# Per-tile interleaving of value projection, probability transposes and output accumulation in the SELF and CROSS groups, with matching reordering on the Tensor, Scalar and Vector engines

A Trainium2 kernel in raw Bass, reviewed for correctness before it was run.

## The reference

~~~python
import numpy as np
import jax
import jax.numpy as jnp
def _softmax(x, axis=-1):
    return jax.nn.softmax(x, axis=axis)
def _gelu(x):
    return jax.nn.gelu(x, approximate=True)
def _silu(x):
    return jax.nn.silu(x)
def _sigmoid(x):
    return jax.nn.sigmoid(x)
def _layernorm(x, axis=-1, eps=1e-05):
    m = jnp.mean(x, axis=axis, keepdims=True)
    v = jnp.var(x, axis=axis, keepdims=True)
    return (x - m) / jnp.sqrt(v + eps)
def _scatter_add(tgt, idx, src, axis=0):
    return tgt.at[idx].add(src)
def _segment_sum(src, seg, n):
    return jax.ops.segment_sum(src, seg, n)
kernel_name = 'mk_xattn_seq_d2_seqx_r8_9d7c83'
def setup_inputs(seed: int=0):
    np.random.seed(seed)
    _w = jnp.asarray
    def _rec_inputs():
        import jax
        import jax.numpy as jnp
        _rk = jax.random.key(seed)
        x = 7.22e-05 + 1 * jax.random.normal(jax.random.fold_in(_rk, 1), (32, 64, 128), jnp.float32)
        _lenS = 64 - jax.random.randint(jax.random.fold_in(_rk, 7), (32,), 0, max(1, 64 // 4) + 1, jnp.int32)
        _lenS2 = 64 - jax.random.randint(jax.random.fold_in(_rk, 8), (32,), 0, max(1, 64 // 4) + 1, jnp.int32)
        _ctx_768P = jax.random.normal(jax.random.fold_in(_rk, 11), (32, 16, 96), jnp.float32)
        _ctx_768c = jax.random.dirichlet(jax.random.fold_in(_rk, 511), 0.3 * jnp.ones((16,), jnp.float32), (32, 64))
        _ctx_768t = jnp.einsum('bsk,bkd->bsd', _ctx_768c, _ctx_768P)
        _ctx_768t = _ctx_768t * jax.lax.rsqrt(jnp.mean(jnp.square(_ctx_768t)) + 1e-12) * 0.953939
        ctx_768 = 0.000651243 + 0.998673 * (_ctx_768t + 0.3 * jax.random.normal(jax.random.fold_in(_rk, 611), (32, 64, 96), jnp.float32))
        return (x, ctx_768)
    x, ctx_768 = _rec_inputs()
    def _L0_xattn_setup():
        import jax, jax.numpy as jnp
        import numpy as np
        HEADS = 16
        D_HEAD = 64
        EPS = 1e-05
        def _ln(x, g, b):
            m = jnp.mean(x, axis=-1, keepdims=True)
            v = jnp.var(x, axis=-1, keepdims=True)
            return (x - m) * jax.lax.rsqrt(v + EPS) * g + b
        def _attn(xq, xc, Wq, Wk, Wv, Wo, bo):
            B, N, _ = xq.shape
            S = xc.shape[1]
            q = (xq @ Wq).reshape(B, N, HEADS, D_HEAD)
            k = (xc @ Wk).reshape(B, S, HEADS, D_HEAD)
            v = (xc @ Wv).reshape(B, S, HEADS, D_HEAD)
            scale = D_HEAD ** (-0.5)
            scores = jnp.einsum('bnhd,bshd->bhns', q, k) * scale
            attn = jax.nn.softmax(scores, axis=-1)
            out = jnp.einsum('bhns,bshd->bnhd', attn, v).reshape(B, N, HEADS * D_HEAD)
            return out @ Wo + bo
        def _geglu_ff(x, Wp, bp, Wf, bf):
            h = x @ Wp + bp
            a, gate = jnp.split(h, 2, axis=-1)
            return a * jax.nn.gelu(gate, approximate=False) @ Wf + bf
        key = jax.random.key(seed)
        ks = jax.random.split(key, 16)
        dim, ctx, inner, ffin = (128, 96, HEADS * D_HEAD, 4 * 128)
        def w(k, i, o):
            return jax.random.normal(k, (i, o), jnp.float32) * i ** (-0.5)
        inp = {'x': jax.random.normal(ks[0], (4, 256, dim), jnp.float32), 'context': jax.random.normal(ks[1], (4, 77, ctx), jnp.float32), 'Wq1': w(ks[2], dim, inner), 'Wk1': w(ks[3], dim, inner), 'Wv1': w(ks[4], dim, inner), 'Wo1': w(ks[5], inner, dim), 'bo1': jnp.zeros((dim,), jnp.float32), 'Wq2': w(ks[6], dim, inner), 'Wk2': w(ks[7], ctx, inner), 'Wv2': w(ks[8], ctx, inner), 'Wo2': w(ks[9], inner, dim), 'bo2': jnp.zeros((dim,), jnp.float32), 'Wp': w(ks[10], dim, 2 * ffin), 'bp': jnp.zeros((2 * ffin,), jnp.float32), 'Wf': w(ks[11], ffin, dim), 'bf': jnp.zeros((dim,), jnp.float32), 'g1': jnp.ones((dim,), jnp.float32), 'b1': jnp.zeros((dim,), jnp.float32), 'g2': jnp.ones((dim,), jnp.float32), 'b2': jnp.zeros((dim,), jnp.float32), 'g3': jnp.ones((dim,), jnp.float32), 'b3': jnp.zeros((dim,), jnp.float32)}
        return inp
    _L0_xattn_all = _L0_xattn_setup()
    _L0_xattn_in = {k: v for k, v in _L0_xattn_all.items() if k in ('Wq1', 'Wk1', 'Wv1', 'Wo1', 'bo1', 'Wq2', 'Wk2', 'Wv2', 'Wo2', 'bo2', 'Wp', 'bp', 'Wf', 'bf', 'g1', 'b1', 'g2', 'b2', 'g3', 'b3')}
    del _L0_xattn_all
    def _L1_xattn_setup():
        import jax, jax.numpy as jnp
        import numpy as np
        LATENT = 128
        TEXT = 96
        HEADS = 16
        HEAD_DIM = LATENT // HEADS
        SCALE = HEAD_DIM ** (-0.5)
        LN_EPS = 1e-05
        key = jax.random.key(seed)
        ks = jax.random.split(key, 16)
        B, Tx, Txf = (4, 512, 32)
        def lin(k, fan_in, fan_out):
            bound = 1.0 / np.sqrt(fan_in)
            kw, kb = jax.random.split(k)
            W = jax.random.uniform(kw, (fan_in, fan_out), jnp.float32, -bound, bound)
            b = jax.random.uniform(kb, (fan_out,), jnp.float32, -bound, bound)
            return (W, b)
        Wq, bq = lin(ks[0], LATENT, LATENT)
        Wk, bk = lin(ks[1], TEXT, LATENT)
        Wv, bv = lin(ks[2], TEXT, LATENT)
        Wo, bo = lin(ks[3], LATENT, LATENT)
        W1, b1 = lin(ks[4], LATENT, 4 * LATENT)
        W2, b2 = lin(ks[5], 4 * LATENT, LATENT)
        return {'x': jax.random.normal(ks[6], (B, Tx, LATENT), jnp.float32), 'xf': jax.random.normal(ks[7], (B, Txf, TEXT), jnp.float32), 'Wq': Wq, 'bq': bq, 'Wk': Wk, 'bk': bk, 'Wv': Wv, 'bv': bv, 'Wo': Wo, 'bo': bo, 'ln_g': jnp.ones((LATENT,), jnp.float32), 'ln_b': jnp.zeros((LATENT,), jnp.float32), 'W1': W1, 'b1': b1, 'W2': W2, 'b2': b2}
    _L1_xattn_all = _L1_xattn_setup()
    _L1_xattn_in = {k: v for k, v in _L1_xattn_all.items() if k in ('Wq', 'bq', 'Wk', 'bk', 'Wv', 'bv', 'Wo', 'bo', 'ln_g', 'ln_b', 'W1', 'b1', 'W2', 'b2')}
    del _L1_xattn_all
    return {'x': x, 'ctx_768': ctx_768, 'L0_xattn_Wq1': _L0_xattn_in['Wq1'], 'L0_xattn_Wk1': _L0_xattn_in['Wk1'], 'L0_xattn_Wv1': _L0_xattn_in['Wv1'], 'L0_xattn_Wo1': _L0_xattn_in['Wo1'], 'L0_xattn_bo1': _L0_xattn_in['bo1'], 'L0_xattn_Wq2': _L0_xattn_in['Wq2'], 'L0_xattn_Wk2': _L0_xattn_in['Wk2'], 'L0_xattn_Wv2': _L0_xattn_in['Wv2'], 'L0_xattn_Wo2': _L0_xattn_in['Wo2'], 'L0_xattn_bo2': _L0_xattn_in['bo2'], 'L0_xattn_Wp': _L0_xattn_in['Wp'], 'L0_xattn_bp': _L0_xattn_in['bp'], 'L0_xattn_Wf': _L0_xattn_in['Wf'], 'L0_xattn_bf': _L0_xattn_in['bf'], 'L0_xattn_g1': _L0_xattn_in['g1'], 'L0_xattn_b1': _L0_xattn_in['b1'], 'L0_xattn_g2': _L0_xattn_in['g2'], 'L0_xattn_b2': _L0_xattn_in['b2'], 'L0_xattn_g3': _L0_xattn_in['g3'], 'L0_xattn_b3': _L0_xattn_in['b3'], 'L1_xattn_Wq': _L1_xattn_in['Wq'], 'L1_xattn_bq': _L1_xattn_in['bq'], 'L1_xattn_Wk': _L1_xattn_in['Wk'], 'L1_xattn_bk': _L1_xattn_in['bk'], 'L1_xattn_Wv': _L1_xattn_in['Wv'], 'L1_xattn_bv': _L1_xattn_in['bv'], 'L1_xattn_Wo': _L1_xattn_in['Wo'], 'L1_xattn_bo': _L1_xattn_in['bo'], 'L1_xattn_ln_g': _L1_xattn_in['ln_g'], 'L1_xattn_ln_b': _L1_xattn_in['ln_b'], 'L1_xattn_W1': _L1_xattn_in['W1'], 'L1_xattn_b1': _L1_xattn_in['b1'], 'L1_xattn_W2': _L1_xattn_in['W2'], 'L1_xattn_b2': _L1_xattn_in['b2']}
def reference(x, ctx_768, L0_xattn_Wq1, L0_xattn_Wk1, L0_xattn_Wv1, L0_xattn_Wo1, L0_xattn_bo1, L0_xattn_Wq2, L0_xattn_Wk2, L0_xattn_Wv2, L0_xattn_Wo2, L0_xattn_bo2, L0_xattn_Wp, L0_xattn_bp, L0_xattn_Wf, L0_xattn_bf, L0_xattn_g1, L0_xattn_b1, L0_xattn_g2, L0_xattn_b2, L0_xattn_g3, L0_xattn_b3, L1_xattn_Wq, L1_xattn_bq, L1_xattn_Wk, L1_xattn_bk, L1_xattn_Wv, L1_xattn_bv, L1_xattn_Wo, L1_xattn_bo, L1_xattn_ln_g, L1_xattn_ln_b, L1_xattn_W1, L1_xattn_b1, L1_xattn_W2, L1_xattn_b2):
    import jax
    import jax.numpy as jnp
    def _L0_xattn_ref(x, context, Wq1, Wk1, Wv1, Wo1, bo1, Wq2, Wk2, Wv2, Wo2, bo2, Wp, bp, Wf, bf, g1, b1, g2, b2, g3, b3):
        import jax, jax.numpy as jnp
        import numpy as np
        HEADS = 16
        D_HEAD = 64
        EPS = 1e-05
        def _ln(x, g, b):
            m = jnp.mean(x, axis=-1, keepdims=True)
            v = jnp.var(x, axis=-1, keepdims=True)
            return (x - m) * jax.lax.rsqrt(v + EPS) * g + b
        def _attn(xq, xc, Wq, Wk, Wv, Wo, bo):
            B, N, _ = xq.shape
            S = xc.shape[1]
            q = (xq @ Wq).reshape(B, N, HEADS, D_HEAD)
            k = (xc @ Wk).reshape(B, S, HEADS, D_HEAD)
            v = (xc @ Wv).reshape(B, S, HEADS, D_HEAD)
            scale = D_HEAD ** (-0.5)
            scores = jnp.einsum('bnhd,bshd->bhns', q, k) * scale
            attn = jax.nn.softmax(scores, axis=-1)
            out = jnp.einsum('bhns,bshd->bnhd', attn, v).reshape(B, N, HEADS * D_HEAD)
            return out @ Wo + bo
        def _geglu_ff(x, Wp, bp, Wf, bf):
            h = x @ Wp + bp
            a, gate = jnp.split(h, 2, axis=-1)
            return a * jax.nn.gelu(gate, approximate=False) @ Wf + bf
        x = _attn(_ln(x, g1, b1), _ln(x, g1, b1), Wq1, Wk1, Wv1, Wo1, bo1) + x
        x = _attn(_ln(x, g2, b2), context, Wq2, Wk2, Wv2, Wo2, bo2) + x
        x = _geglu_ff(_ln(x, g3, b3), Wp, bp, Wf, bf) + x
        return x
    def _L1_xattn_ref(x, xf, Wq, bq, Wk, bk, Wv, bv, Wo, bo, ln_g, ln_b, W1, b1, W2, b2):
        import jax, jax.numpy as jnp
        import numpy as np
        LATENT = 128
        TEXT = 96
        HEADS = 16
        HEAD_DIM = LATENT // HEADS
        SCALE = HEAD_DIM ** (-0.5)
        LN_EPS = 1e-05
        B, Tx, D = x.shape
        Txf = xf.shape[1]
        q = (x @ Wq + bq).reshape(B, Tx, HEADS, HEAD_DIM).transpose(0, 2, 1, 3)
        k = (xf @ Wk + bk).reshape(B, Txf, HEADS, HEAD_DIM).transpose(0, 2, 1, 3)
        v = (xf @ Wv + bv).reshape(B, Txf, HEADS, HEAD_DIM).transpose(0, 2, 1, 3)
        scores = jnp.einsum('bhqd,bhkd->bhqk', q * SCALE, k)
        probs = jax.nn.softmax(scores, axis=-1)
        attn = jnp.einsum('bhqk,bhkd->bhqd', probs, v)
        out = attn.transpose(0, 2, 1, 3).reshape(B, Tx, D)
        out = out @ Wo + bo
        mu = jnp.mean(out, axis=-1, keepdims=True)
        var = jnp.var(out, axis=-1, keepdims=True)
        h = (out - mu) * jax.lax.rsqrt(var + LN_EPS) * ln_g + ln_b
        h = jax.nn.gelu(h @ W1 + b1, approximate=False)
        ffn = h @ W2 + b2
        out = out + ffn
        return x + out
    x = _L0_xattn_ref(x, ctx_768, L0_xattn_Wq1, L0_xattn_Wk1, L0_xattn_Wv1, L0_xattn_Wo1, L0_xattn_bo1, L0_xattn_Wq2, L0_xattn_Wk2, L0_xattn_Wv2, L0_xattn_Wo2, L0_xattn_bo2, L0_xattn_Wp, L0_xattn_bp, L0_xattn_Wf, L0_xattn_bf, L0_xattn_g1, L0_xattn_b1, L0_xattn_g2, L0_xattn_b2, L0_xattn_g3, L0_xattn_b3)
    x = _L1_xattn_ref(x, ctx_768, L1_xattn_Wq, L1_xattn_bq, L1_xattn_Wk, L1_xattn_bk, L1_xattn_Wv, L1_xattn_bv, L1_xattn_Wo, L1_xattn_bo, L1_xattn_ln_g, L1_xattn_ln_b, L1_xattn_W1, L1_xattn_b1, L1_xattn_W2, L1_xattn_b2)
    return x
_drawn_inputs = setup_inputs
def setup_inputs(seed=0):
    import zlib
    import numpy as np
    out = dict(_drawn_inputs(seed))
    spreads = {'L0_xattn_bo1': (0.0, 0.1),
     'L0_xattn_bo2': (0.0, 0.1),
     'L0_xattn_bp': (0.0, 0.1),
     'L0_xattn_bf': (0.0, 0.1),
     'L0_xattn_g1': (1.0, 0.2),
     'L0_xattn_b1': (0.0, 0.1),
     'L0_xattn_g2': (1.0, 0.2),
     'L0_xattn_b2': (0.0, 0.364),
     'L0_xattn_g3': (1.0, 0.2),
     'L0_xattn_b3': (0.0, 0.1),
     'L1_xattn_ln_g': (1.0, 0.2),
     'L1_xattn_ln_b': (0.0, 0.5)}
    factors = {'L1_xattn_bq': 26.188, 'L1_xattn_bk': 64.0, 'L1_xattn_b1': 4.459, 'L1_xattn_b2': 3.097}
    for name, (base, spread) in spreads.items():
        noise = np.random.default_rng([zlib.crc32(name.encode()), seed]).standard_normal(out[name].shape)
        drawn = base * np.exp(spread * noise) if base else spread * noise
        out[name] = jnp.asarray(drawn.astype(out[name].dtype))
    for name, factor in factors.items():
        out[name] = (out[name] * factor).astype(out[name].dtype)
    return out
~~~

## The kernel before

This version passed the check below.

Parts that the change does not touch are left out, as marked.

~~~python
import concourse.bass as bass
from concourse import mybir
from contextlib import ExitStack
F32 = mybir.dt.float32
F32R = mybir.dt.float32r
ACT = mybir.ActivationFunctionType
ALU = mybir.AluOpType
AX = mybir.AxisListType
B, N, D, C = 32, 64, 128, 96
H, DH = 16, 64
H1 = D // H
FF = 4 * D
EPS = 1e-5
ROWS = 128
TILES = B * N // ROWS
T = 2
GB = T * ROWS // N
GR = T * ROWS
GROUPS = TILES // T
PAIRS = H // 2
BANK = 512
SELF, CROSS, GEGLU, CROSS2, FFN = range(5)
PHASES = 5
WITH_CTX = (CROSS, CROSS2)
K_BY_DVE = (3, 4)
Z_BY_ACT = (0, 1, 2)
# ... lines 27 to 53 left out
class Counts:
    def __init__(self):
# ... lines 56 to 61 left out
        for p in range(PHASES):
            for g in range(GROUPS):
                self.group(p, g)
    def tick(self, name, key, n=1):
        self.total[name] = self.total.get(name, 0) + n
        self.value[(name, *key)] = self.total[name]
    def use(self, kind, p, g, i=0):
        self.tick("full", (kind, p, g, i))
        for name, n in zip(("act", "dve"), copiers("up1" if kind == "up" and p == FFN else kind, i)):
# ... lines 71 to 76 left out
    def x(self, p, g):
        if p != CROSS2:
            for name in ("stats", "mean", "rstd", "biased"):
                self.tick(name, (p, g))
            if p == FFN:
                self.tick("summed2", (p, g))
        self.tick("normed", (p, g))
        if p != CROSS2:
            self.tick("high", (p, g))
            self.tick("rest", (p, g))
        if p in WITH_CTX:
            self.tick(f"ctx{g % 2}", (p, g), 16)
            self.tick("ctx_turned", (p, g))
        self.use("x", p, g)
    def p(self, p, g):
        for kind, n in {SELF: [("k", 8)], CROSS: [("k", 8)], CROSS2: [("qk", 1), ("v", 1)]}.get(p, [("up", 4)]):
            for i in range(n):
                self.use(kind, p, g, i)
                if kind == "up" and p == GEGLU:
                    self.tick("gelu", (p, g, i))
        if p == CROSS2:
            for t in range(T):
                self.tick("masked", (p, g, t))
    def group(self, p, g):
        self.start[("act", p, g)] = self.total["act"]
        self.start[("dve", p, g)] = self.total["dve"]
        self.start[("uses", p, g)] = len(self.uses)
        one, two = Step(p, g).ahead(1), Step(p, g).ahead(2)
        if p in (SELF, CROSS):
            for t in range(T):
                self.softmax(p, g, t)
            if one.phase != GEGLU:
                self.p(one.phase, one.first)
            for i in range(8):
                self.use("z", p, g, i)
            if one.phase == GEGLU:
                self.p(one.phase, one.first)
            for t in range(T):
                self.turned(p, g, t)
            self.x(two.phase, two.first)
            self.tick("out0", (p, g))
            self.use("out1", p, g)
        elif p == CROSS2:
            if one.phase == CROSS2:
                self.p(one.phase, one.first)
            self.softmax(p, g, 1)
            if g > 0:
                self.finish(p, g - 1)
            self.turned(p, g, 0)
            if one.phase == CROSS2:
                self.x(two.phase, two.first)
            self.tick("out0", (p, g))
            self.turned(p, g, 1)
            if one.phase == CROSS2:
                self.softmax(one.phase, one.first, 0)
            self.use("out1", p, g)
            for t in range(T):
                self.tick("norm", (p, g, t))
            if one.phase != CROSS2:
                self.x(two.phase, two.first)
                self.p(one.phase, one.first)
                self.finish(p, g)
        else:
            if one:
                self.p(one.phase, one.first)
            if two:
                self.x(two.phase, two.first)
            self.use("down", p, g)
            if one and one.phase == CROSS2:
                self.softmax(one.phase, one.first, 0)
    def softmax(self, p, g, t):
        for name in ("scores", "max", "shifted", "exp"):
            self.tick(name, (p, g, t))
        if p != CROSS2:
            for name in ("sums", "recip", "probs"):
                self.tick(name, (p, g, t))
    def turned(self, p, g, t):
        for c in range(2):
            self.tick("turned", (p, g, t, c))
# ... lines 156 to 177 left out
def attention_blocks(nc, w, out):
    cnt = Counts()
    ctx = ExitStack()
    with ctx:
        def sb(name, shape, dt=F32):
            return ctx.enter_context(nc.sbuf_tensor(name, shape, dt))
        def ps(name, shape):
            return ctx.enter_context(nc.psum_tensor(name, shape, F32))
        def sem(name):
            return ctx.enter_context(nc.semaphore(name))
# ... lines 188 to 234 left out
        BIAS = 100
        FIRST_VECTORS = {G1: "L0_xattn_g1", B1_: "L0_xattn_b1", BIAS + BO1: "L0_xattn_bo1"}
        VECTORS = {G2: "L0_xattn_g2", B2_: "L0_xattn_b2", G3: "L0_xattn_g3", B3_: "L0_xattn_b3", G4: "L1_xattn_ln_g",
# ... lines 238 to 310 left out
        def key_copy(s, i):
            bank = stage[cnt.bank("k", s, i)]
            return (kt[:, :, 2 * i:2 * i + 2, :].rearrange("p b h n -> p h b n"),
                    bank[:, :].rearrange("p (h b n) -> p h b n", h=2, b=GB))
        def value_copy(s, i, b):
            t, e, c = i // 4, i // 2 % 2, i % 2
            bank = stage[cnt.bank("z", s, i)]
# ... lines 318 to 321 left out
        def _(sp):
# ... lines 323 to 365 left out
            def store(step):
                sp.wait_ge(dve, cnt.at("dve", step, kind="down"))
                sp.dma_start(o[:, bass.ds(step.at(T), T), :],
                             row_slice(rows2, step, 0, T).rearrange("p (t d) -> p t d", d=D)).then_inc(stored, 16)
# ... lines 370 to 376 left out
        def _(pe):
# ... lines 378 to 380 left out
            def wait_stage(n, group):
                if group is not None:
                    into = n - cnt.start[("uses", group.phase, group.first)]
                    if into == 2:
                        pe.wait_ge(dve, cnt.start_of("dve", group))
                    if into < 3:
                        return
# ... lines 388 to 392 left out
                if a:
                    pe.wait_ge(act, cnt.at("act", Step(p, g, turn, turns), i, kind=kind))
                if v:
                    pe.wait_ge(dve, cnt.at("dve", Step(p, g, turn, turns), i, kind=kind))
            def three(dst, weights, moving, start=True):
                (wh, wr), (mh, mr) = weights, moving
# ... lines 399 to 401 left out
            def fold(p):
                s0 = Step(p, 0)
                for m, key in enumerate("kqv"):
                    k = C if p == CROSS and key != "q" else D
                    pe.wait_ge(loaded_w[p][key], 16)
                    for c in range(2):
                        n, bank = stage_for("wt", s0, 2 * m + c)
# ... lines 409 to 413 left out
                        last.then_inc(full, 1)
                pe.wait_ge(act, cnt.at("act", s0, 4, kind="wt"))
                pe.wait_ge(dve, cnt.at("dve", s0, 5, kind="wt"))
                k = kdim[p]
                for i in range(4):
# ... lines 419 to 425 left out
                    last.then_inc(full, 1)
                pe.wait_ge(loaded_w[p]["o"], 16)
                for i in range(4):
                    c, e = divmod(i, 2)
# ... lines 430 to 437 left out
            def x_step(s, group):
                n, bank = stage_for("x", s)
                wait_stage(n, group)
                pe.wait_ge(normed, cnt.at("normed", s))
                if s.phase in WITH_CTX:
                    pe.wait_ge(ctx_loaded[s.parity], cnt.at(f"ctx{s.parity}", s))
                    for t in range(T):
                        last = nc.tensor.transpose(bank[0:C, GR + t * ROWS:GR + (t + 1) * ROWS],
# ... lines 446 to 450 left out
            def p_step(s, group):
                par = s.parity
                if s.phase != CROSS2:
                    pe.wait_ge(rest, cnt.at("rest", s))
                if s.phase in (SELF, CROSS):
                    k = kdim[s.phase]
                    if s.phase == SELF and group is None:
                        pe.wait_ge(act, cnt.at("act", Step(SELF, 0), 3, kind="fb"))
                        pe.wait_ge(dve, cnt.at("dve", Step(SELF, 0), 3, kind="fb"))
                    for i in range(8):
                        n, bank = stage_for("k", s, i)
# ... lines 462 to 479 left out
                else:
                    if s.turn is None and s.first == 0:
                        pe.wait_ge(rest_w, 1 if s.phase == GEGLU else 2)
                    for i in range(4):
                        n, bank = stage_for("up", s, i)
                        wait_stage(n, group)
                        if s.phase == GEGLU:
                            three(bank[:, 0:GR], [m[:, i * 128:(i + 1) * 128] for m in wp_s], [m[:, :] for m in src[par]])
                            last = three(bank[:, GR:2 * GR], [m[:, FF + i * 128:FF + (i + 1) * 128] for m in wp_s],
                                         [m[:, :] for m in src[par]])
                        else:
                            last = three(bank[:, 0:GR], [m[:, i * 128:(i + 1) * 128] for m in w1_s],
                                         [m[:, :] for m in src[par]])
                        last.then_inc(full, 1)
            def scores_step(s, t):
                if s.phase == CROSS2:
                    pe.wait_ge(masked, cnt.at("masked", s, t))
                stat = (qT if s.phase == CROSS2 else xT)[s.parity]
                for c in range(2):
                    for b in range(2):
                        last = nc.tensor.matmul(scp[64 * b:64 * b + 64, 2 * t + c, :],
                                                stat[:, (2 * t + b) * N:(2 * t + b + 1) * N],
                                                kt[:, 2 * t + b, 8 * c:8 * c + 8, :], start=True, stop=True)
                last.then_inc(scores, 1)
            def z_step(s):
                k = kdim[s.phase]
                for i in range(8):
                    t, e, c = i // 4, i // 2 % 2, i % 2
                    n, bank = stage_for("z", s, i)
                    wait_stage(n, s)
                    last = three(bank[:, :], [m[0:k, t * ROWS:(t + 1) * ROWS] for m in src[s.parity]],
                                 [m[0:k, e, 4 * c:4 * c + 4, :] for m in fold_b[s.phase]])
                    last.then_inc(full, 1)
            def turn_step(s, t):
                if s.phase == CROSS2:
                    pe.wait_ge(exped, cnt.at("exp", s, t))
                else:
                    pe.wait_ge(probs, cnt.at("probs", s, t))
                for c in range(2):
                    for q in range(4):
                        a = 4 * c + q
                        last = nc.tensor.transpose(scp[:, 2 * t + c, q * 128:(q + 1) * 128],
                                                   pr[t][:, a * 128:(a + 1) * 128], ident[:, :])
                    last.then_inc(turned, 1)
            def out_step(s, t):
                if t == 0:
                    bank, done = out0p, out0
                else:
                    n, bank = stage_for("out1", s)
                    wait_stage(n, s)
                    done = full
                pe.wait_ge(pt_act, cnt.at("pt_act", s, t))
                if s.phase != CROSS2:
                    pe.wait_ge(pt_dve, cnt.at("pt_dve", s, t))
                if s.phase != CROSS2 and t == 0:
                    pe.wait_ge(act, cnt.at("act", s, 7, kind="z"))
                    pe.wait_ge(dve, cnt.at("dve", s, 7, kind="z"))
                for a in range(PAIRS):
                    for b in range(2):
                        if s.phase == CROSS2:
                            v = 2 * (H1 + 1)
                            last = nc.tensor.matmul(bank[64 * b:64 * b + 64, a * v:(a + 1) * v],
                                                    pt[t][:, a, 64 * b:64 * b + 64],
                                                    vb[s.parity][:, 2 * t + b, a, :], start=True, stop=True)
                        else:
                            last = nc.tensor.matmul(bank[64 * b:64 * b + 64, 0:D], pt[t][:, a, 64 * b:64 * b + 64],
                                                    zt[:, 2 * t + b, a, :], start=(a == 0), stop=(a == PAIRS - 1))
                last.then_inc(done, 1)
            def at_step(s, group):
                n, bank = stage_for("at", s)
                wait_stage(n, group)
                pe.wait_ge(dve, cnt.at("dve", s, kind="out1"))
                for t in range(T):
                    last = nc.tensor.transpose(bank[:, t * ROWS:(t + 1) * ROWS], att[:, t, :], ident[:, :])
                last.then_inc(full, 1)
            def wo_step(s, group):
                n, bank = stage_for("wo", s)
                wait_stage(n, group)
                pe.wait_ge(act, cnt.at("act", s, kind="at"))
                for t in range(T):
                    last = nc.tensor.matmul(bank[:, t * D:(t + 1) * D], attT[:, t * ROWS:(t + 1) * ROWS],
                                            wo1[:, :], start=True, stop=True)
                last.then_inc(full, 1)
            def group(s):
                one, two = s.ahead(1), s.ahead(2)
                pe.wait_ge(act, cnt.start_of("act", s))
                pe.wait_ge(dve, cnt.start_of("dve", s) - 1)
                if s.phase in (SELF, CROSS):
                    scores_step(s, 0)
                    scores_step(s, 1)
                    if one.phase != GEGLU:
                        p_step(one, s)
                    z_step(s)
                    if one.phase == GEGLU:
                        p_step(one, s)
                    turn_step(s, 0)
                    turn_step(s, 1)
                    x_step(two, s)
                    out_step(s, 0)
                    out_step(s, 1)
                elif s.phase == CROSS2:
                    before, last = s.before(), one.phase != CROSS2
                    if not last:
                        p_step(one, s)
                    scores_step(s, 1)
                    if before:
                        at_step(before, s)
                    turn_step(s, 0)
                    if before:
                        wo_step(before, s)
                    if not last:
                        x_step(two, s)
                    out_step(s, 0)
                    turn_step(s, 1)
                    if not last:
                        scores_step(one, 0)
                    out_step(s, 1)
                    if last:
                        x_step(two, s)
# ... lines 599 to 601 left out
                else:
# ... lines 603 to 615 left out
                    if one and one.phase == CROSS2:
                        scores_step(one, 0)
            pe.wait_ge(made_ident, 2)
            fold(SELF)
            x_step(Step(SELF, 0), None)
            x_step(Step(SELF, 1), None)
            fold(CROSS)
            p_step(Step(SELF, 0), None)
            pe.wait_ge(loaded_ffn, 16 * 8)
            each_group(pe, group)
        @block.scalar
        def _(sc):
            def copy(dst, s):
                return nc.scalar.activation(dst, s, ACT.Copy)
            def fold(p):
                s0, k = Step(p, 0), kdim[p]
                for m, key in enumerate("kqv"):
                    kk = k if key != "q" else D
                    sc.wait_ge(full, cnt.at("full", s0, 2 * m, kind="wt"))
                    bank = stage[cnt.bank("wt", s0, 2 * m)]
                    copy(turned_w[key][:, 0:4, 0:kk],
                         bank[:, :].rearrange("p (q k) -> p q k", q=4)[:, :, 0:kk]).then_inc(act, 1)
                for kind, dst in (("fa", fold_a[p]), ("fb", fold_b[p])):
                    for i in range(4):
                        c, e = divmod(i, 2)
                        sc.wait_ge(full, cnt.at("full", s0, i, kind=kind))
                        bank = stage[cnt.bank(kind, s0, i)]
                        copy(parts(kind, dst[0], c, e, k),
                             bank[0:k, :].rearrange("p (q d) -> p q d", q=4)).then_inc(act, 1)
            def x_step(s):
                sc.wait_ge(full, cnt.at("full", s, kind="x"))
                bank = stage[cnt.bank("x", s)]
                if s.phase == CROSS2:
# ... lines 649 to 653 left out
                if s.phase in WITH_CTX:
                    last = copy(cT[s.parity][:, :], bank[0:C, GR:2 * GR])
                last.then_inc(act, 1)
                if s.phase == CROSS2:
                    return
                k = C if s.phase == CROSS else D
                sc.wait_ge(act, cnt.at("act", s, kind="x"))
                copy(src[s.parity][0][0:k, :], (cT if s.phase == CROSS else xT)[s.parity][:, :]).then_inc(high, 1)
            def p_step(s, which=None):
                par = s.parity
                if s.phase in (SELF, CROSS):
                    for i in which:
                        if i in K_BY_DVE:
                            continue
                        sc.wait_ge(full, cnt.at("full", s, i, kind="k"))
                        copy(*key_copy(s, i)).then_inc(act, 1)
                elif s.phase == CROSS2:
                    sc.wait_ge(full, cnt.at("full", s, kind="qk"))
                    bank = stage[cnt.bank("qk", s)]
                    nc.scalar.activation(qT[par][:, :], bank[:, 0:GR], ACT.Identity, bias=cols[:, BQ:BQ + 1])
                    nc.scalar.activation(kT[par][:, :], bank[:, GR:2 * GR], ACT.Identity,
                                         bias=cols[:, BK:BK + 1]).then_inc(act, 1)
                else:
                    for i in range(4):
                        sc.wait_ge(full, cnt.at("full", s, i, kind="up"))
                        bank = stage[cnt.bank("up", s, i)]
                        if s.phase == GEGLU:
                            if i >= 2:
                                sc.wait_ge(dve, cnt.at("dve", s, i - 2, kind="up"))
                            nc.scalar.activation(ge[i % 2][:, :], bank[:, GR:2 * GR], ACT.Gelu,
                                                 bias=cols[:, BP + 4 + i:BP + 5 + i]).then_inc(gelued, 1)
                        else:
                            nc.scalar.activation(hid[par][:, i, :], bank[:, 0:GR], ACT.Gelu,
                                                 bias=cols[:, BF1 + i:BF1 + i + 1]).then_inc(act, 1)
            def exp_step(s, t):
                sc.wait_ge(shifted, cnt.at("shifted", s, t))
                nc.scalar.activation(pr[t][:, :], pr[t][:, :], ACT.Exp, scale=scale[s.phase]).then_inc(exped, 1)
            def pt_step(s, t):
                banks = 2 if s.phase == CROSS2 else 1
                for c in range(banks):
                    sc.wait_ge(turned, cnt.at("turned", s, t, c))
                    last = copy(pt[t][:, 4 * c:4 * c + 4, :],
                                scp[:, 2 * t + c, :].rearrange("p (q n) -> p q n", q=4))
                last.then_inc(pt_act, 1)
            def at_step(s):
                sc.wait_ge(full, cnt.at("full", s, kind="at"))
                copy(attT[:, :], stage[cnt.bank("at", s)][:, 0:GR]).then_inc(act, 1)
            def group(s):
                one, two = s.ahead(1), s.ahead(2)
                if s.phase in (SELF, CROSS):
                    exp_step(s, 0)
                    if one.phase == GEGLU:
                        exp_step(s, 1)
                    else:
                        p_step(one, range(3))
                        exp_step(s, 1)
                        p_step(one, range(3, 8))
                    for i in range(8):
                        sc.wait_ge(full, cnt.at("full", s, i, kind="z"))
                        for b in range(2 if i in Z_BY_ACT else 1):
                            copy(*value_copy(s, i, b)).then_inc(act, 1)
                    if one.phase == GEGLU:
                        p_step(one)
                    pt_step(s, 0)
                    pt_step(s, 1)
                    x_step(two)
                elif s.phase == CROSS2:
                    before, last = s.before(), one.phase != CROSS2
                    if not last:
                        p_step(one)
                    exp_step(s, 0)
                    if before:
                        at_step(before)
                    pt_step(s, 0)
                    if not last:
                        x_step(two)
                    exp_step(s, 1)
                    pt_step(s, 1)
                    if last:
                        x_step(two)
                        p_step(one)
                        at_step(s)
                else:
                    if one:
                        p_step(one)
                    if two:
                        x_step(two)
            sc.wait_ge(made_ident, 2)
            nc.scalar.activation(seen_act[:, :], ident[:, 0:1], ACT.Exp)
            fold(SELF)
            sc.wait_ge(loaded_first, 16 * len(FIRST_VECTORS))
            x_step(Step(SELF, 0))
            x_step(Step(SELF, 1))
            fold(CROSS)
            p_step(Step(SELF, 0), range(8))
            sc.wait_ge(loaded_ffn, 16 * 8)
            copy(wp_s[0][:, :], wp[:, :]).then_inc(high_w, 1)
            copy(w1_s[0][:, :], w1[:, :]).then_inc(high_w, 1)
            sc.wait_ge(loaded_small, 16 * len(VECTORS))
            each_group(sc, group)
        @block.vector
        def _(ve):
            def fold_turn(p):
                s0, k = Step(p, 0), kdim[p]
                for m, key in enumerate("kqv"):
                    kk = k if key != "q" else D
                    ve.wait_ge(full, cnt.at("full", s0, 2 * m + 1, kind="wt"))
                    bank = stage[cnt.bank("wt", s0, 2 * m + 1)]
                    nc.vector.tensor_copy(turned_w[key][:, 4:8, 0:kk],
                                          bank[:, :].rearrange("p (q k) -> p q k", q=4)[:, :, 0:kk]).then_inc(dve, 1)
            def fold_rest(p, kind, dst):
                s0, k = Step(p, 0), kdim[p]
                for i in range(4):
                    c, e = divmod(i, 2)
                    ve.wait_ge(act, cnt.at("act", s0, i, kind=kind))
                    bank = stage[cnt.bank(kind, s0, i)]
                    nc.vector.tensor_tensor(parts(kind, dst[1], c, e, k),
                                            bank[0:k, :].rearrange("p (q d) -> p q d", q=4),
                                            parts(kind, dst[0].bitcast(F32), c, e, k), ALU.subtract).then_inc(dve, 1)
            def stats_step(s):
                buf = rows2 if s.phase == FFN else rows
                for t in range(T):
                    last = nc.vector.bn_stats(stats[s.parity][:, t, :], row_slice(buf, s, t))
                last.then_inc(stated, 1)
                ve.wait_ge(stated, cnt.at("stats", s))
                nc.vector.tensor_copy(seen[:, :], stats[s.parity][:, T - 1, 0:1])
                for t in range(T):
                    last = nc.vector.bn_aggr(mv[s.parity][:, t, :], stats[s.parity][:, t, :])
                last.then_inc(meaned, 1)
                ve.wait_ge(meaned, cnt.at("mean", s))
                nc.vector.tensor_scalar(veps[s.parity][:, :], mv[s.parity][:, :, 1], EPS, None, ALU.add)\
                    .then_inc(epsed, 1)
            def norm_step(s):
                if s.phase == CROSS2:
                    nc.vector.tensor_copy(xn[:, :, :], row_slice(rows, s, 0, T).rearrange("p (t d) -> p t d", t=T))\
                        .then_inc(normed, 1)
                    return
                ve.wait_ge(rooted, cnt.at("rstd", s))
                buf = rows2 if s.phase == FFN else rows
                for t in range(T):
# ... lines 794 to 796 left out
            def p_step(s, which=range(4)):
                par = s.parity
                if s.phase in (SELF, CROSS):
                    for i in K_BY_DVE:
                        ve.wait_ge(full, cnt.at("full", s, i, kind="k"))
                        nc.vector.tensor_copy(*key_copy(s, i)).then_inc(dve, 1)
                elif s.phase == CROSS2 and which[0] == 0:
                    ve.wait_ge(full, cnt.at("full", s, kind="v"))
                    bank = stage[cnt.bank("v", s)]
                    for t in range(T):
                        for b in range(2):
                            for e in range(2):
                                h = slice(64 * b, 64 * b + 64)
                                v = bank[h, t * D:(t + 1) * D].rearrange("p (a e d) -> p a e d", e=2, d=H1)[:, :, e, :]
                                vv = bias[h, BV, :].rearrange("p (a e d) -> p a e d", e=2, d=H1)[:, :, e, :]
                                last = nc.vector.tensor_tensor(
                                    vb[par][64 * e:64 * e + 64, 2 * t + b, :, e * (H1 + 1):e * (H1 + 1) + H1],
                                    v, vv, ALU.add)
                    last.then_inc(dve, 1)
                elif s.phase == GEGLU:
                    for i in which:
                        ve.wait_ge(gelued, cnt.at("gelu", s, i))
                        bank = stage[cnt.bank("up", s, i)]
                        nc.vector.scalar_tensor_tensor(hid[par][:, i, :], bank[:, 0:GR], cols[:, BP + i:BP + i + 1],
                                                       ge[i % 2][:, :], op0=ALU.add, op1=ALU.mult).then_inc(dve, 1)
            def max_step(s, t):
                ve.wait_ge(scores, cnt.at("scores", s, t))
                sc3 = scp[:, 2 * t:2 * t + 2, :].rearrange("p c (h n) -> p (c h) n", n=N)
                nc.vector.tensor_reduce(mx[:, t, :], sc3, AX.X, ALU.max).then_inc(maxed, 1)
                ve.wait_ge(maxed, cnt.at("max", s, t))
                nc.vector.tensor_tensor(halves(pr[t][:, :]), sc3, mx[:, t, :, None].to_broadcast([ROWS, H, N]),
                                        ALU.subtract).then_inc(shifted, 1)
            def sum_step(s, t):
                ve.wait_ge(exped, cnt.at("exp", s, t))
                nc.vector.tensor_reduce(sm[:, t, :], halves(pr[t][:, :]), AX.X, ALU.add).then_inc(summed, 1)
                ve.wait_ge(summed, cnt.at("sums", s, t))
                nc.vector.reciprocal(rc[:, t, :], sm[:, t, :]).then_inc(recip, 1)
            def out_step(s, t):
                if t == 0:
                    ve.wait_ge(out0, cnt.at("out0", s))
                    bank = out0p
                else:
                    ve.wait_ge(full, cnt.at("full", s, kind="out1"))
                    bank = stage[cnt.bank("out1", s)]
                if s.phase == CROSS2:
                    o = bank[:, 0:H * (H1 + 1)].rearrange("p (h v) -> p h v", v=H1 + 1)
                    nc.vector.reciprocal(rc[:, t, :, None], o[:, :, H1:H1 + 1]).then_inc(normr, 1)
                    ve.wait_ge(normr, cnt.at("norm", s, t))
                    last = nc.vector.tensor_tensor(att[:, t, :].rearrange("p (h v) -> p h v", v=H1), o[:, :, 0:H1],
                                                   rc[:, t, :, None].to_broadcast([ROWS, H, H1]), ALU.mult)
                    if t == 1:
                        last.then_inc(dve, 1)
                else:
                    r = row_slice(rows, s, t)
                    last = nc.vector.tensor_tensor(r, bank[:, 0:D], r, ALU.add)
                    if t == 1:
                        last.then_inc(dve, 1)
            def wo_step(s):
                ve.wait_ge(full, cnt.at("full", s, kind="wo"))
                bank = stage[cnt.bank("wo", s)]
                nc.vector.tensor_tensor(row_slice(rows2, s, 0, T).rearrange("p (t d) -> p t d", t=T),
                                        bank[:, 0:GR].rearrange("p (t d) -> p t d", t=T),
                                        bias[:, None, BO3, :].to_broadcast([ROWS, T, D]), ALU.add).then_inc(dve, 1)
            def group(s):
                one, two = s.ahead(1), s.ahead(2)
                if s.phase in (SELF, CROSS):
                    stats_step(two)
                    max_step(s, 0)
                    max_step(s, 1)
                    norm_step(two)
                    if one.phase != GEGLU:
                        p_step(one)
                    sum_step(s, 0)
                    sum_step(s, 1)
                    for i in range(8):
                        if i not in Z_BY_ACT:
                            ve.wait_ge(full, cnt.at("full", s, i, kind="z"))
                            nc.vector.tensor_copy(*value_copy(s, i, 1)).then_inc(dve, 1)
                    if one.phase == GEGLU:
                        p_step(one)
                    for t in range(T):
                        ve.wait_ge(turned, cnt.at("turned", s, t, 1))
                        nc.vector.tensor_copy(pt[t][:, 4:8, :],
                                              scp[:, 2 * t + 1, :].rearrange("p (q n) -> p q n", q=4)).then_inc(pt_dve, 1)
                    out_step(s, 0)
                    out_step(s, 1)
                elif s.phase == CROSS2:
                    before, last = s.before(), one.phase != CROSS2
                    max_step(s, 0)
                    if before:
                        out_step(before, 1)
                    if last:
                        max_step(s, 1)
                    if two.phase == FFN:
                        stats_step(two)
                    norm_step(two)
                    if not last:
                        p_step(one)
                        max_step(s, 1)
                    if before:
                        wo_step(before)
                    out_step(s, 0)
                    if last:
                        stats_step(s.ahead(3))
                        out_step(s, 1)
                        wo_step(s)
                else:
                    if s.phase == GEGLU:
                        if two.phase != CROSS2:
                            stats_step(two)
                        p_step(one, (0, 1))
                        norm_step(two)
                        p_step(one, (2, 3))
                    elif two:
                        norm_step(two)
                        if s.ahead(3):
                            stats_step(s.ahead(3))
                    ve.wait_ge(full, cnt.at("full", s, kind="down"))
                    if s.phase == GEGLU:
                        ve.wait_ge(biased, cnt.at("biased", s))
                    else:
                        ve.wait_ge(summed2, cnt.at("summed2", s))
                    bank = stage[cnt.bank("down", s)]
                    r = row_slice(rows if s.phase == GEGLU else rows2, s, 0, T)
                    nc.vector.tensor_tensor(r, bank[:, 0:GR], r, ALU.add).then_inc(dve, 1)
            fold_turn(SELF)
            ve.wait_ge(loaded_rows[0], 16)
            stats_step(Step(SELF, 0))
            stats_step(Step(SELF, 1))
            fold_rest(SELF, "fa", fold_a[SELF])
            norm_step(Step(SELF, 0))
            fold_rest(SELF, "fb", fold_b[SELF])
            ve.wait_ge(full, cnt.at("full", Step(SELF, 0), kind="x"))
            norm_step(Step(SELF, 1))
            fold_turn(CROSS)
            fold_rest(CROSS, "fa", fold_a[CROSS])
            fold_rest(CROSS, "fb", fold_b[CROSS])
            p_step(Step(SELF, 0))
            ve.wait_ge(loaded_rows[1], 48)
            ve.wait_ge(loaded_small, 16 * len(VECTORS))
            each_group(ve, group, tail_ffn=4)
        @block.gpsimd
        def _(gp):
# ... lines 940 to 983 left out
            def mask_step(s, group):
                gp.wait_ge(act, cnt.at("act", s, kind="qk"))
                for t in range(T):
                    if group.phase == CROSS2:
# ... lines 988 to 1028 left out
_OUTS = [((B, N, D), "float32")]
def kernel(**inputs):
# ... lines 1031 to 1036 left out
    for name, value in inputs.items():
        a = _np.ascontiguousarray(value)
        arrays[f"in_{name}_dram"] = a
        aps[name] = nc.dram_tensor(f"in_{name}_dram", a.shape, _mybir.dt.from_np(a.dtype), kind="ExternalInput").ap()
    outs = [nc.dram_tensor(f"out_{i}_dram", shape, _mybir.dt.from_np(_np.dtype(dtype)), kind="ExternalOutput").ap()
# ... lines 1042 to 1046 left out
~~~

## The change

In the self- and cross-attention groups, the first tile's output product used to wait until all eight value banks and both tiles' transposes were finished. The change splits the value work by bank. Tile 0 is now turned, multiplied and added to the residual while tile 1's value banks are still being produced. The output product waits per half of the head pairs, only for the value copies it reads, and `norm_step(two)` moves behind the first softmax sum so that the probabilities start earlier. The semaphore bookkeeping in `Counts.group` follows the new order.

~~~diff
--- before.py
+++ after.py
@@ -106,16 +106,17 @@
             for t in range(T):
                 self.softmax(p, g, t)
             if one.phase != GEGLU:
                 self.p(one.phase, one.first)
-            for i in range(8):
-                self.use("z", p, g, i)
+            for t in range(T):
+                for i in range(4):
+                    self.use("z", p, g, 4 * t + i)
+                self.turned(p, g, t)
+                if t == 0:
+                    self.tick("out0", (p, g))
             if one.phase == GEGLU:
                 self.p(one.phase, one.first)
-            for t in range(T):
-                self.turned(p, g, t)
             self.x(two.phase, two.first)
-            self.tick("out0", (p, g))
             self.use("out1", p, g)
         elif p == CROSS2:
             if one.phase == CROSS2:
                 self.p(one.phase, one.first)
@@ -500,11 +501,11 @@
                         last = nc.tensor.matmul(scp[64 * b:64 * b + 64, 2 * t + c, :],
                                                 stat[:, (2 * t + b) * N:(2 * t + b + 1) * N],
                                                 kt[:, 2 * t + b, 8 * c:8 * c + 8, :], start=True, stop=True)
                 last.then_inc(scores, 1)
-            def z_step(s):
+            def z_step(s, banks):
                 k = kdim[s.phase]
-                for i in range(8):
+                for i in banks:
                     t, e, c = i // 4, i // 2 % 2, i % 2
                     n, bank = stage_for("z", s, i)
                     wait_stage(n, s)
                     last = three(bank[:, :], [m[0:k, t * ROWS:(t + 1) * ROWS] for m in src[s.parity]],
@@ -530,12 +531,13 @@
                     done = full
                 pe.wait_ge(pt_act, cnt.at("pt_act", s, t))
                 if s.phase != CROSS2:
                     pe.wait_ge(pt_dve, cnt.at("pt_dve", s, t))
-                if s.phase != CROSS2 and t == 0:
-                    pe.wait_ge(act, cnt.at("act", s, 7, kind="z"))
-                    pe.wait_ge(dve, cnt.at("dve", s, 7, kind="z"))
                 for a in range(PAIRS):
+                    if s.phase != CROSS2 and a % 4 == 0:
+                        i = 4 * t + 2 + a // 4
+                        pe.wait_ge(act, cnt.at("act", s, i, kind="z"))
+                        pe.wait_ge(dve, cnt.at("dve", s, i, kind="z"))
                     for b in range(2):
                         if s.phase == CROSS2:
                             v = 2 * (H1 + 1)
                             last = nc.tensor.matmul(bank[64 * b:64 * b + 64, a * v:(a + 1) * v],
@@ -568,15 +570,18 @@
                     scores_step(s, 0)
                     scores_step(s, 1)
                     if one.phase != GEGLU:
                         p_step(one, s)
-                    z_step(s)
+                    z_step(s, (0, 1, 2))
+                    turn_step(s, 0)
+                    z_step(s, (3,))
+                    out_step(s, 0)
+                    z_step(s, (4, 5, 6))
+                    turn_step(s, 1)
+                    z_step(s, (7,))
                     if one.phase == GEGLU:
                         p_step(one, s)
-                    turn_step(s, 0)
-                    turn_step(s, 1)
                     x_step(two, s)
-                    out_step(s, 0)
                     out_step(s, 1)
                 elif s.phase == CROSS2:
                     before, last = s.before(), one.phase != CROSS2
                     if not last:
@@ -694,29 +699,35 @@
                     sc.wait_ge(turned, cnt.at("turned", s, t, c))
                     last = copy(pt[t][:, 4 * c:4 * c + 4, :],
                                 scp[:, 2 * t + c, :].rearrange("p (q n) -> p q n", q=4))
                 last.then_inc(pt_act, 1)
+            def z_step(s, banks):
+                for i in banks:
+                    sc.wait_ge(full, cnt.at("full", s, i, kind="z"))
+                    for b in range(2 if i in Z_BY_ACT else 1):
+                        copy(*value_copy(s, i, b)).then_inc(act, 1)
             def at_step(s):
                 sc.wait_ge(full, cnt.at("full", s, kind="at"))
                 copy(attT[:, :], stage[cnt.bank("at", s)][:, 0:GR]).then_inc(act, 1)
             def group(s):
                 one, two = s.ahead(1), s.ahead(2)
                 if s.phase in (SELF, CROSS):
                     exp_step(s, 0)
                     if one.phase == GEGLU:
+                        z_step(s, (0,))
                         exp_step(s, 1)
+                        z_step(s, (1, 2))
                     else:
                         p_step(one, range(3))
                         exp_step(s, 1)
                         p_step(one, range(3, 8))
-                    for i in range(8):
-                        sc.wait_ge(full, cnt.at("full", s, i, kind="z"))
-                        for b in range(2 if i in Z_BY_ACT else 1):
-                            copy(*value_copy(s, i, b)).then_inc(act, 1)
+                        z_step(s, (0, 1, 2))
+                    pt_step(s, 0)
+                    z_step(s, (3, 4, 5, 6))
+                    pt_step(s, 1)
+                    z_step(s, (7,))
                     if one.phase == GEGLU:
                         p_step(one)
-                    pt_step(s, 0)
-                    pt_step(s, 1)
                     x_step(two)
                 elif s.phase == CROSS2:
                     before, last = s.before(), one.phase != CROSS2
                     if not last:
@@ -830,8 +841,17 @@
                 ve.wait_ge(exped, cnt.at("exp", s, t))
                 nc.vector.tensor_reduce(sm[:, t, :], halves(pr[t][:, :]), AX.X, ALU.add).then_inc(summed, 1)
                 ve.wait_ge(summed, cnt.at("sums", s, t))
                 nc.vector.reciprocal(rc[:, t, :], sm[:, t, :]).then_inc(recip, 1)
+            def z_step(s, banks):
+                for i in banks:
+                    if i not in Z_BY_ACT:
+                        ve.wait_ge(full, cnt.at("full", s, i, kind="z"))
+                        nc.vector.tensor_copy(*value_copy(s, i, 1)).then_inc(dve, 1)
+            def pt_step(s, t):
+                ve.wait_ge(turned, cnt.at("turned", s, t, 1))
+                nc.vector.tensor_copy(pt[t][:, 4:8, :],
+                                      scp[:, 2 * t + 1, :].rearrange("p (q n) -> p q n", q=4)).then_inc(pt_dve, 1)
             def out_step(s, t):
                 if t == 0:
                     ve.wait_ge(out0, cnt.at("out0", s))
                     bank = out0p
@@ -862,24 +882,22 @@
                 if s.phase in (SELF, CROSS):
                     stats_step(two)
                     max_step(s, 0)
                     max_step(s, 1)
-                    norm_step(two)
                     if one.phase != GEGLU:
                         p_step(one)
                     sum_step(s, 0)
+                    norm_step(two)
                     sum_step(s, 1)
-                    for i in range(8):
-                        if i not in Z_BY_ACT:
-                            ve.wait_ge(full, cnt.at("full", s, i, kind="z"))
-                            nc.vector.tensor_copy(*value_copy(s, i, 1)).then_inc(dve, 1)
+                    z_step(s, (0, 1, 2))
+                    pt_step(s, 0)
+                    z_step(s, (3, 4))
+                    out_step(s, 0)
+                    z_step(s, (5, 6))
+                    pt_step(s, 1)
+                    z_step(s, (7,))
                     if one.phase == GEGLU:
                         p_step(one)
-                    for t in range(T):
-                        ve.wait_ge(turned, cnt.at("turned", s, t, 1))
-                        nc.vector.tensor_copy(pt[t][:, 4:8, :],
-                                              scp[:, 2 * t + 1, :].rearrange("p (q n) -> p q n", q=4)).then_inc(pt_dve, 1)
-                    out_step(s, 0)
                     out_step(s, 1)
                 elif s.phase == CROSS2:
                     before, last = s.before(), one.phase != CROSS2
                     max_step(s, 0)
~~~

## The check

The check is the build for the chip, then a run in the instruction-level simulator with its race detector on. The run must end, and the outputs must be finite and agree with the reference within bounds. The ways it can end:

A. it passes
B. a data race: two accesses to the same memory (SBUF, PSUM or DRAM) that nothing orders, a PSUM bank conflict among them
C. a semaphore race: a wait that different increments can meet, or an increment or clear that is not ordered with a wait and can change what the wait sees
D. deadlock or hang: instructions wait on each other for ever, whether the build finds the cycle, the simulator stops, or the run times out
E. NaN or inf turns up in an output or on the way
F. wrong values: finite, but they differ from the reference by more than the check allows
G. a read of memory that was never written or still holds another tile's data, or an access out of bounds
H. the build refuses the kernel: no space, an operand or instruction that the hardware rules do not allow, or a check of the builder such as low-precision accumulation
I. the chip stops the program with an error

## The review, before the run

**Order of uses and counts.** The stage uses keep the order k0–k7, z0–z7, [up0–up3], x, out1.
- PE emits z0–z2, turn0, z3, out0, z4–z6, turn1, z7, so `full` still rises in use order.
- ACT runs z0–z2, pt0, z3–z6, pt1, z7, x. The z copies add 2,2,2,1,1,1,1,1 to `act`, in use order.
- DVE adds to `dve` at k3, k4, z3, z4, z5, z6, z7, [up], out1, also in use order.
- `turned`, `out0`, `pt_act` and `pt_dve` are separate semaphores. `out0` is still ticked once per group and the others tile 0 then tile 1, with unchanged totals per group, so rolled turns keep their stride.

**Stage banks.** Reuse is three uses later.
- z3 needs z0's two ACT copies, z6 needs both halves of z3, and z7 needs both halves of z4. Each is copied before any step that waits on the later bank.
- At the next group's start, `cnt.start_of("dve", s) - 1` still covers z7. The `into == 2` wait covers out1.

**zt.** Bank i holds t=i//4, e=i//2%2, c=i%2. Pair a needs both e at c=a//4, and the later of those two is `4 * t + 2 + a // 4`.
- For t=0 the waits are z2 then z3; for t=1 they are z6 then z7. The earlier bank of each pair is implied by in-order increments.
- z4–z7 write batches 2 and 3 while out0 reads batches 0 and 1.
- The next group's z0 copy needs a `full` that PE raises after out1.

**out0p.** DVE's tile 0 add has no `dve` increment, but it precedes out1, which has one. The next group's out0 follows its third stage use. In the GEGLU hand-over that use is z2, which still comes before out0.

**scp, pr, pt.** turn0 waits for `probs`, which follows both DVE reads of the scores. The next scores come after both out steps, which waited on `pt_act` and `pt_dve`. ACT and DVE read different scp banks. ACT and DVE copies of one z bank read opposite 64-partition halves, which the Trainium skill's PSUM page allows.

**Accumulation.** Waits now sit between a=3 and a=4 of an open group. No other matmul goes to that bank in between, and the two b halves occupy different quadrants, so `start=(a == 0)` clears nothing that belongs to the other half.

**Deadlock walk.**
- PE out0 needs DVE pt0 and z3; DVE does both before its z4 wait. PE then issues z4, and DVE reaches out0.
- PE turn1 needs `probs` for tile 1, hence sum1, which DVE finishes before pt0.
- In the GEGLU branch, ACT's z0 between the exps needs only PE's first stage use. The first three up banks wait for z5, z6 and z7 copies, all issued earlier on ACT and DVE.

**norm_step(two).** It now follows k3/k4 and sum0. The previous read of `xn` is ordered by the `scores` wait in `max_step`. `rooted` needs only `stats_step(two)`. PE's x step comes much later.

**Least trust.** Three places rest on elided code.
- `cnt.at("dve", s, 2, kind="z")` asks for a use with no DVE copier. It works if `use` ticks with n=0, which `tick` handles, and is a key error at build if zeros are skipped.
- On GpSimd, a wait for `normed(two)` placed before `rest(one)` would now form a cycle through k3. `rest(one)` naturally belongs to the end of the preceding group, because its input `high` is made there.
- The row bias for s must precede `probs(s, 0)`, since out0 no longer follows turn1. Its x step runs two groups ahead, so this is very likely.

**Numerics, shapes, dtypes.** The same operations run on the same operands with the same summation order. No buffer is new, and each read still waits for the copies or products it reads, so no unwritten read arises.

Chances: A 85%, B 4%, C 1%, D 4%, E 0.5%, F 1%, G 0.5%, H 3.5%, I 0.5%.

Forecast: A

## The result

The version passed the check.

## Which parts matter

Each of these was run through the same check:

- the change without its part at lines 866 to 881 (from `norm_step(two)`) of the kernel before: deadlocked ("DeadlockException: Deadlock detected! / simulate(): machine quiescent with 8 timeline(s) still parked — deadlock: /   core 0 I-3060: parked on SemWait { wait: SyncWait { sync_type: semaphore, id: 100, ant_name: Some("stage_full"), wait_mode: sem_ge_reg, wait_value: None, wait_reg: Some("Activation_tmp_3057") }, receive_overhead_ns: 8 }")

## Why

**What the change alters.** No semaphore gets a new target value from the `Counts.group` edit, as far as its lines are printed. The stage uses remain k, z0 to z7, then the up banks if `one` is GEGLU, then x and out1. `turned` still ticks tile 0 before tile 1, and `out0` once per group. The change is therefore one of instruction order on three engines, plus finer waits in PE's `out_step`.

**The three engine orders must fit together.** This is the riskiest place.
- PE runs z0 to z2, turn 0, z3, `out_step(s, 0)`, z4 to z6, turn 1, z7.
- ACT runs z0 to z2, `pt_step(s, 0)`, z3 to z6, `pt_step(s, 1)`, z7.
- DVE runs `pt_step(s, 0)`, z3, z4, `out_step(s, 0)`, z5, z6, `pt_step(s, 1)`, z7. Its `z_step(s, (0, 1, 2))` does nothing, because of `Z_BY_ACT = (0, 1, 2)`.

PE's `out_step(s, 0)` stands before z4 and waits at `pe.wait_ge(pt_dve, cnt.at("pt_dve", s, t))`. On DVE the increment it needs stands before DVE's wait for z4, so PE is released and z4 follows.

**The run with a part left out confirms this.** Without the change's part at lines 866 to 881 the DVE keeps its old order: the copies of z3 to z7 all stand before the first `pt_dve` increment. PE stands at `out_step(s, 0)` waiting for `pt_dve`. DVE, ahead of that increment, waits for z4's `full`, and PE issues z4 only after `out_step(s, 0)`. Neither can move.

The tool reported "Deadlock detected!" with 8 timelines parked. The one it prints waits on "stage_full" through a register named "Activation_tmp_3057". That fits ACT waiting for z4 after `pt_step(s, 0)`. The other seven are not printed, and the bank number is read from the code, not from the message.

**Half waits on zt.** Bank i holds `t, e, c = i // 4, i // 2 % 2, i % 2`. Pairs 0 to 3 of tile t need banks 4t and 4t+2; pairs 4 to 7 need 4t+1 and 4t+3. `i = 4 * t + 2 + a // 4` names the later bank of each pair, and increments in use order cover the earlier one. Dropping the `+ 2` would let the matmul read values not yet copied (not run).

**out0p.** DVE's tile 0 add carries no increment, since `if t == 1` guards it. In the new order z5, z6 and z7 increment `dve` after it on the same in-order engine. The next group's `pe.wait_ge(dve, cnt.start_of("dve", s) - 1)` reaches z7.

**scp, and the open accumulation.** Turn 0 writes banks 0 and 1 while tile 1's scores stay in banks 2 and 3. The waits between pairs 3 and 4 pause an open accumulation, but no other matmul enters its bank there. By the Trainium skill's PSUM page, the two b halves are independent because they lie in different quadrants.

**Not settled.** Only the whole DVE part was left out, so no run isolates moving `norm_step(two)` behind `sum_step(s, 0)`, the half waits, or the PE and ACT parts. The orders that rest on lines left out, such as the residual bias and GpSimd's waits, are shown only by the pass as a whole.

## On a chip

The Trainium skill's PSUM page says that two engines in one bank and quadrant at once raise an error on the chip and mostly give colliding readers wrong data. The new overlap of ACT and DVE copies with PE writes is kept apart by semaphores or by separate banks, as far as the code is printed, and passed the race detector, but no chip run is shown. Any gain in speed is likewise not shown.

## The review in hindsight

The review was right. The deciding step was "PE out0 needs DVE pt0 and z3; DVE does both before its z4 wait." This is the relation that the run without the DVE part breaks, and that run deadlocks.

The zt step was also sound: it worked out the later bank of each pair and noted that in-order increments cover the earlier one.

Its three places of least trust rested on left-out lines: the lookup for a bank with no DVE copier, a possible GpSimd cycle, and the residual bias. The pass shows that none of them fails here.

Its out0p step was right too, though it took a longer way, through out1's increment and the next group's third stage use. The nearer cover in the new order is that DVE's z5, z6 and z7 increments follow the tile 0 add, so the wait at the group's start already suffices. The conclusion does not change.

## What to carry to other kernels

When work on one engine is split so that a consumer runs between two batches of a producer, write out the new order on every engine that feeds the consumer. Each feeder must make its contribution before it waits for the second batch. Here, leaving one engine in the old order was enough to deadlock although the other edits stayed in place. Unchanged semaphore totals do not protect against this, because the cycle lies in program order.
